# A change to a kernel

A Trainium2 kernel in raw Bass. Each change is traced through the code before it is run; then its result is given, and at the end why.

## The inputs

From the reference program:

~~~python
kernel_name = 'mk_dlrm_tower_d1_rec_r8_4334e6'
~~~

The reference program's inputs, by name, type and shape:

~~~text
dense_ctx: float32 [512, 16]
ids: int32 [512, 27]
tbl_0: float32 [125000, 128]
tbl_1: float32 [12500, 128]
tbl_2: float32 [12500, 128]
tbl_3: float32 [1250, 128]
tbl_4: float32 [12500, 128]
tbl_5: float32 [1000, 128]
tbl_6: float32 [12500, 128]
tbl_7: float32 [1250, 128]
tbl_8: float32 [1250, 128]
tbl_9: float32 [12500, 128]
tbl_10: float32 [1000, 128]
tbl_11: float32 [12500, 128]
tbl_12: float32 [1000, 128]
tbl_13: float32 [1250, 128]
tbl_14: float32 [12500, 128]
tbl_15: float32 [1250, 128]
tbl_16: float32 [1250, 128]
tbl_17: float32 [1250, 128]
tbl_18: float32 [1250, 128]
tbl_19: float32 [12500, 128]
tbl_20: float32 [1250, 128]
tbl_21: float32 [1250, 128]
tbl_22: float32 [1250, 128]
tbl_23: float32 [1000, 128]
tbl_24: float32 [1000, 128]
tbl_25: float32 [1000, 128]
tbl_26: float32 [1250, 128]
W_top1: float32 [367, 512]
b_top1: float32 [512]
W_top2: float32 [512, 256]
b_top2: float32 [256]
W_top3: float32 [256, 1]
~~~

## The kernel

This version passes the check below.

~~~python
import concourse.bass as bass
from concourse import mybir
from contextlib import ExitStack
def dlrm_tower(nc, dense_rows, ids, picked_ids, gathered_tables, picked_tables,
               w1_chunks, b1_cols, w2, b2_cols, w3_cols, out):
    fp32 = mybir.dt.float32
    fp32r = mybir.dt.float32r
    i32 = mybir.dt.int32
    ALU = mybir.AluOpType
    ACT = mybir.ActivationFunctionType
    P = 128
    FG = len(gathered_tables)
    FP, B = picked_ids.shape
    F = FG + FP
    D = gathered_tables[0].shape[1]
    T = B // P
    S = 4
    G = P // S
    QUADS = [list(range(f, min(f + 4, FG))) for f in range(0, FG, 4)]
    NQ = len(QUADS)
    GB = 4
    GU = 2 * GB
    U = G // GU
    J = F - 1
    DN = dense_rows.shape[0]
    NB = F // WIDTH
    NC = len(CHUNKS)
    PAIR_ROWS = [sum(WIDTH * (end - first) for b, first, end in chunk) for chunk in CHUNKS]
    ROWS = PAIR_ROWS[:NC - 1] + [PAIR_ROWS[NC - 1] + DN]
    N1 = w2.shape[0] // P
    N2 = w2.shape[1] // P
    ORDER = [0, 2, 1, 3]
    V = P
    CH = [t.shape[0] // V for t in picked_tables]
    CM = max(CH)
    WARM_UP = 10
    BY_ACT = [2] * FP
    HOT_SPLIT = 3
    PAUSE = 448
    TABLES = 3
    RING = 10
    DUE = [2, 3, 4, 5, 7, 8, 9, 10, 11]
    DURING_PICKS = len(DUE)
    ctx = ExitStack()
    with ctx:
        def sb(name, shape, dt=fp32):
            return ctx.enter_context(nc.sbuf_tensor(name, shape, dt))
        def pb(name, shape, dt=fp32):
            return ctx.enter_context(nc.psum_tensor(name, shape, dt))
        def sem(name):
            return ctx.enter_context(nc.semaphore(name))
        ids_sb = sb("ids_sb", [P, T, FG], i32)
        pick_ids = sb("pick_ids", [V, TABLES, B], i32)
        row_int = sb("row_int", [V, 2, CM], i32)
        row_no = sb("row_no", [V, 2, CM])
        table = sb("table", [V, TABLES, CM, D])
        parts = sb("parts", [V, 2, 2, CM, D], fp32r)
        hot = sb("hot", [V, 2, CM, B], fp32r)
        ident = sb("ident", [P, P])
        pause = sb("pause", [P, PAUSE])
        rows = sb("rows", [P, RING, 4, D])
        ET = sb("ET", [P, T, G, F, S])
        gram = sb("gram", [S * J, 2, S, F, G])
        zT = sb("zT", [P, T, NC, P])
        w1_sb = sb("w1_sb", [P, NC, N1 * P])
        w2_sb = sb("w2_sb", [P, N1, N2 * P])
        w3_sb = sb("w3_sb", [P, N2])
        b1_sb = sb("b1_sb", [P, N1])
        b2_sb = sb("b2_sb", [P, N2])
        h1 = sb("h1", [P, N1, P])
        h2 = sb("h2", [P, N2, P])
        y_sb = table[0:1, 0, 0:B // D, :].rearrange("o a d -> o (a d)")
        psT = pb("psT", [P, 2, 4, P])
        psG = pb("psG", [P, 2, 2, 512])
        psH = pb("psH", [P, 2, 4, P])
        def h1_psum(t, n):
            return psG[:, n // 2, n % 2, 0:P] if t == T - 1 else psH[:, n // 2, n % 2, :]
        def h2_psum(t, n):
            return psH[:, n, 2, :] if t == T - 1 else psH[:, 0, 2 + n, :]
        def y_psum(t):
            return psH[0:1, 0 if t == T - 1 else 1, 3, :]
        psP = psG[:, :, 0, :]
        psN = psH[:, 1, 0, 0:2 * CM].rearrange("p (x c) -> p x c", x=2)
        blocks = nc.dram_tensor("pair_blocks", (T, NB, S, J, WIDTH * G), fp32, kind="Internal").ap()
        ids_in = sem("ids_in")
        paused = sem("paused")
        ident_zero = sem("ident_zero")
        ident_ready = sem("ident_ready")
        w1_in = sem("w1_in")
        w2_in = sem("w2_in")
        small_in = sem("small_in")
        dense_in = sem("dense_in")
        gathered = [[sem(f"gathered_{t}_{q}") for q in range(NQ)] for t in range(T)]
        pick_ids_in = [sem(f"pick_ids_in_{k}") for k in range(FP)]
        row_int_ready = sem("row_int_ready")
        row_no_ready = sem("row_no_ready")
        table_in = [sem(f"table_in_{k}") for k in range(FP)]
        distance_ready = sem("distance_ready")
        last_hot_ready = sem("last_hot_ready")
        hot_ready = sem("hot_ready")
        high_ready = sem("high_ready")
        first_half_ready = sem("first_half_ready")
        low_ready = sem("low_ready")
        filled = sem("filled")
        picked = sem("picked")
        picked_out = sem("picked_out")
        et_dve = sem("et_dve")
        et_act = sem("et_act")
        multiplied = sem("multiplied")
        gram_dve = sem("gram_dve")
        gram_act = sem("gram_act")
        blocks_out = [sem(f"blocks_out_{t}") for t in range(T)]
        chunk_in = [[sem(f"chunk_in_{t}_{c}") for c in range(NC)] for t in range(T)]
        l1_done = sem("l1_done")
        l2_done = sem("l2_done")
        l3_done = sem("l3_done")
        h1_dve = sem("h1_dve")
        h1_act = sem("h1_act")
        h2_dve = sem("h2_dve")
        h2_act = sem("h2_act")
        y_ready = sem("y_ready")
        out_done = sem("out_done")
        def write_blocks(eng, t, s):
            src = gram[s:S * J:S, t % 2, s, :, :].rearrange("i (b j) g -> i b (j g)", b=NB)
            eng.dma_start(blocks[t, :, s, :, :].rearrange("b i x -> i b x"), src).then_inc(blocks_out[t], 16)
        def read_pairs(eng, t, c):
            r = 0
            for b, first, end in CHUNKS[c]:
                n = WIDTH * (end - first)
                src = blocks[t, b, :, first:end, :].rearrange("s i (j g) -> (i j) s g", g=G)
                eng.dma_start(zT[r:r + n, t, c, :].rearrange("r (s g) -> r s g", s=S), src).then_inc(chunk_in[t][c], 16)
                r += n
        def row_number(k, c):
            return row_no[:, int(CH[k] != min(CH)), c:c + 1]
        BY_DVE = [n >= DURING_PICKS and n % 2 == 0 for n in range(T * NQ)]
        def wait_copied(eng, n):
            if sum(BY_DVE[:n]):
                eng.wait_ge(et_dve, sum(BY_DVE[:n]))
            if n - sum(BY_DVE[:n]):
                eng.wait_ge(et_act, n - sum(BY_DVE[:n]))
        def quad_views(n):
            fs = QUADS[n % NQ]
            return (ET[:, n // NQ, :, fs[0]:fs[-1] + 1, :],
                    psT[:, n % 2, 0:len(fs), :].rearrange("d f (s g) -> d g f s", s=S))
        def unit_views(m, bank):
            t, u = divmod(m, U)
            g = GU * u + GB * bank
            return (gram[:, t % 2, :, :, g:g + GB].rearrange("p s j g -> p g j s"),
                    psG[0:S * J, m % 2, bank, 0:GB * S * F].rearrange("p (g j s) -> p g j s", j=F, s=S))
        def units(t):
            return [("unit", U * t + u) for u in range(U)]
        def quads(a, b):
            return [("quad", n) for n in range(a, b)]
        def mlp(t):
            return [("layer1", t), ("layer2", t), ("layer2_end", t)]
        steps = units(0) + quads(9, 10) + units(1) + quads(10, 12) + mlp(0) + units(2)
        steps += quads(12, 13) + [("layer3", 0)] + quads(13, 14) + mlp(1) + quads(14, 16) + [("layer3", 1)] + units(3)
        steps += mlp(2) + [("chunk", 0), ("layer3", T - 2), ("chunk", 1), ("chunk", 2),
("chunk", 3), ("relu1", T - 1), ("layer2", T - 1), ("layer3", T - 1)]
        block = ctx.enter_context(nc.Block())
        @block.sync
        def _(sp):
            sp.dma_start(ids_sb[:, :, :], ids).then_inc(ids_in, 16)
            for k in range(FP):
                if k >= TABLES:
                    sp.wait_ge(hot_ready, 2 * (k - TABLES + 1))
                    sp.wait_ge(last_hot_ready, sum(BY_ACT[:k - TABLES + 1]))
                if k >= 1:
                    sp.dma_start(pick_ids[:, k % TABLES, :], picked_ids[k].partition_broadcast(V)
                                 ).then_inc(pick_ids_in[k], 16)
                if k >= TABLES:
                    sp.wait_ge(low_ready, k - TABLES + 1)
                sp.dma_start(table[:, k % TABLES, 0:CH[k], :],
                             picked_tables[k].rearrange("(p c) d -> p c d", c=CH[k])).then_inc(table_in[k], 16)
            sp.dma_start(w1_sb[:, :, :], w1_chunks).then_inc(w1_in, 16)
            sp.dma_start(zT[PAIR_ROWS[NC - 1]:ROWS[NC - 1], :, NC - 1, :],
                         dense_rows.rearrange("k (t p) -> k t p", p=P)).then_inc(dense_in, 16)
            sp.dma_start(w2_sb[:, :, :], w2.rearrange("(k p) n -> p k n", p=P)).then_inc(w2_in, 16)
            sp.dma_start(b1_sb[:, :], b1_cols).then_inc(small_in, 16)
            sp.dma_start(b2_sb[:, :], b2_cols).then_inc(small_in, 16)
            sp.dma_start(w3_sb[:, :], w3_cols).then_inc(small_in, 16)
            for t in range(T):
                sp.wait_ge(gram_dve, U * (t + 1))
                sp.wait_ge(gram_act, U * (t + 1))
                for x in range(S if t < T - 1 else S // 2):
                    write_blocks(sp, t, x)
                sp.wait_ge(blocks_out[t], 16 * S)
                for c in range(NC) if t < T - 1 else (0, 2):
                    read_pairs(sp, t, c)
            sp.wait_ge(y_ready, T)
            sp.dma_start(out.rearrange("b o -> o b"), y_sb[:, :]).then_inc(out_done, 16)
            sp.wait_ge(out_done, 16)
        @block.gpsimd
        def _(pool):
            pool.memset(ident[:, :], 0.0).then_inc(ident_zero, 1)
            pool.wait_ge(ident_zero, 1)
            pool.affine_select(out=ident[:, :], in_=ident[:, :], compare_op=ALU.not_equal, fill=1.0, base=0,
                               pattern=[[-1, P]], channel_multiplier=1).then_inc(ident_ready, 1)
            for x, chunks in enumerate((min(CH), max(CH))):
                pool.iota(row_int[:, x, :], pattern=[[1, CM]], base=0, channel_multiplier=chunks
                          ).then_inc(row_int_ready, 1)
            pool.wait_ge(ids_in, 16)
            pauses = 0
            for n in range(T * NQ):
                t, q = divmod(n, NQ)
                if n >= RING:
                    pool.wait_ge(filled, n - RING + 1)
                for x, f in enumerate(QUADS[q]):
                    pool.indirect_dma_start(
                        out=rows[:, n % RING, x, :], out_offset=None, in_=gathered_tables[f],
                        in_offset=bass.IndirectOffsetOnAxis(ap=ids_sb[:, t, f:f + 1], axis=0),
                    ).then_inc(gathered[t][q], 16)
                    if pauses:
                        pool.wait_ge(paused, pauses)
                    pool.memset(pause[:, :], 0.0).then_inc(paused, 1)
                    pauses += 1
            pool.wait_ge(blocks_out[T - 1], 16 * S)
            read_pairs(pool, T - 1, 3)
            read_pairs(pool, T - 1, 1)
        @block.tensor
        def _(pe):
            def transposes(n):
                t, q = divmod(n, NQ)
                pe.wait_ge(gathered[t][q], 16 * len(QUADS[q]))
                if n >= 2:
                    wait_copied(pe, n - 1)
                for x, f in enumerate(QUADS[q]):
                    last = pe.transpose(psT[:, n % 2, x, :], rows[:, n % RING, x, :], ident[:, :])
                last.then_inc(filled, 1)
            def pick(k):
                if k >= 2:
                    pe.wait_ge(picked_out, k - 1)
                for x, ready in enumerate((high_ready, low_ready)):
                    if k == 0 and x == 0:
                        pe.wait_ge(first_half_ready, 1)
                    else:
                        pe.wait_ge(ready, k + 1)
                    for c in range(CH[k]):
                        if k == 0 and x == 0 and c == CH[k] // 2:
                            pe.wait_ge(high_ready, 1)
                        if x == 0:
                            own = CH[k] - BY_ACT[k]
                            if c < own:
                                pe.wait_ge(hot_ready, 2 * k + (1 if c < HOT_SPLIT else 2))
                            else:
                                pe.wait_ge(last_hot_ready, sum(BY_ACT[:k]) + c - own + 1)
                        last = pe.matmul(psP[:, k % 2, :], parts[:, k % 2, x, c, :], hot[:, k % 2, c, :],
                                         start=x == 0 and c == 0, stop=x == 1 and c == CH[k] - 1)
                last.then_inc(picked, 1)
            def product_unit(m):
                t, u = divmod(m, U)
                if u == 0:
                    wait_copied(pe, NQ * (t + 1))
                if m == 0:
                    pe.wait_ge(picked_out, FP)
                for x in range(GU):
                    if x % GB == 0 and m >= 2:
                        pe.wait_ge(gram_dve if x == 0 else gram_act, m - 1)
                    group = ET[:, t, GU * u + x, :, :].rearrange("d f s -> d (f s)")
                    o = psG[0:S * J, m % 2, x // GB, S * F * (x % GB):S * F * (x % GB + 1)]
                    last = pe.matmul(o, group[:, 0:S * J], group, start=True, stop=True)
                    if (x + 1) % GB == 0:
                        last.then_inc(multiplied, 1)
            def layer1(t):
                for c in range(NC):
                    pe.wait_ge(chunk_in[t][c], 16 * len(CHUNKS[c]))
                if t == 0:
                    pe.wait_ge(w1_in, 16)
                    pe.wait_ge(dense_in, 16)
                else:
                    pe.wait_ge(y_ready, t)
                for n in range(N1):
                    for c in range(NC):
                        last = pe.matmul(psH[:, n // 2, n % 2, :], w1_sb[0:ROWS[c], c, P * n:P * (n + 1)],
                                         zT[0:ROWS[c], t, c, :], start=c == 0, stop=c == NC - 1)
                    if n % 2 == 1:
                        last.then_inc(l1_done, 1)
            def last_layer1(c):
                if c == 0:
                    pe.wait_ge(gram_dve, U * T)
                    pe.wait_ge(gram_act, U * T)
                pe.wait_ge(chunk_in[T - 1][c], 16 * len(CHUNKS[c]))
                for n in ORDER:
                    last = pe.matmul(psG[:, n // 2, n % 2, 0:P], w1_sb[0:ROWS[c], c, P * n:P * (n + 1)],
                                     zT[0:ROWS[c], T - 1, c, :], start=c == 0, stop=c == NC - 1)
                    if c == NC - 1:
                        last.then_inc(l1_done, 1)
            def layer2(t, outputs):
                if t == 0:
                    pe.wait_ge(w2_in, 16)
                if t < T - 1:
                    pe.wait_ge(h1_dve, 2 * (t + 1))
                if t < T - 1:
                    order = [(k, n) for n in outputs for k in range(N1)]
                else:
                    order = [(k, n) for n in outputs for k in ORDER]
                first, end = order[0][0], order[-1][0]
                for k, n in order:
                    pe.wait_ge(h1_dve if k < 2 else h1_act, 2 * t + 1 + k % 2)
                    last = pe.matmul(h2_psum(t, n), w2_sb[:, k, P * n:P * (n + 1)], h1[:, k, :],
                                     start=k == first, stop=k == end)
                    if k == end:
                        last.then_inc(l2_done, 1)
            def layer3(t):
                if t == 0:
                    pe.wait_ge(small_in, 48)
                for k in range(N2):
                    if k == 1 and t == T - 1:
                        pe.wait_ge(h2_act, 1)
                    else:
                        pe.wait_ge(h2_dve, N2 * t + k + 1)
                    last = pe.matmul(y_psum(t), w3_sb[:, k:k + 1], h2[:, k, :], start=k == 0, stop=k == N2 - 1)
                last.then_inc(l3_done, 1)
            pe.wait_ge(ident_ready, 1)
            for x in range(WARM_UP):
                pe.matmul(psH[:, 0, 0, :], ident[:, :], ident[:, :], start=True, stop=True)
            for x in range(FP):
                pick(x)
                for n in range(DURING_PICKS):
                    if DUE[n] == x:
                        transposes(n)
            for step, x in steps:
                if step == "unit":
                    product_unit(x)
                elif step == "quad":
                    transposes(x)
                elif step == "layer1":
                    layer1(x)
                elif step == "layer2":
                    layer2(x, range(1 if x < T - 1 else N2))
                elif step == "layer2_end":
                    layer2(x, range(1, N2))
                elif step == "layer3":
                    layer3(x)
                elif step == "chunk":
                    last_layer1(x)
        @block.vector
        def _(dve):
            def quad_copy(n):
                if BY_DVE[n]:
                    dve.wait_ge(filled, n + 1)
                    dve.tensor_copy(*quad_views(n)).then_inc(et_dve, 1)
            def make_hot(k):
                dve.wait_ge(pick_ids_in[k], 16)
                if k >= 2:
                    dve.wait_ge(picked, k - 1)
                own = CH[k] - BY_ACT[k]
                for first, end in ((0, HOT_SPLIT), (HOT_SPLIT, own)):
                    shape = [V, end - first, B]
                    numbers = psN[:, int(CH[k] != min(CH)), first:end]
                    dve.tensor_tensor(hot[:, k % 2, first:end, :], pick_ids[:, k % TABLES, :].unsqueeze(1).to_broadcast(shape),
                                      numbers.unsqueeze(2).to_broadcast(shape), ALU.is_equal).then_inc(hot_ready, 1)
            def split_low(k):
                dve.wait_ge(high_ready, k + 1)
                dve.tensor_tensor(parts[:, k % 2, 1, 0:CH[k], :], table[:, k % TABLES, 0:CH[k], :],
                                  parts[:, k % 2, 0, 0:CH[k], :], ALU.subtract).then_inc(low_ready, 1)
            def unit_copies(m):
                if m // U >= 2:
                    dve.wait_ge(blocks_out[m // U - 2], 16 * S)
                dve.wait_ge(multiplied, 2 * m + 1)
                dve.tensor_copy(*unit_views(m, 0)).then_inc(gram_dve, 1)
            def relu1(t):
                for n in range(2):
                    dve.wait_ge(l1_done, 2 * t + 1 + (2 * n if t == T - 1 else 0))
                    dve.tensor_scalar(h1[:, n, :], h1_psum(t, n), b1_sb[:, n:n + 1], 0.0, ALU.add, ALU.max
                                      ).then_inc(h1_dve, 1)
            def relu2(t):
                if t < T - 1:
                    dve.wait_ge(l2_done, N2 * (t + 1))
                else:
                    dve.wait_ge(l2_done, N2 * t + 1)
                for n in range(N2 if t < T - 1 else 1):
                    dve.tensor_scalar(h2[:, n, :], h2_psum(t, n), b2_sb[:, n:n + 1], 0.0, ALU.add, ALU.max
                                      ).then_inc(h2_dve, 1)
            def take_y(t):
                dve.wait_ge(l3_done, t + 1)
                dve.tensor_copy(y_sb[:, P * t:P * (t + 1)], y_psum(t)).then_inc(y_ready, 1)
            dve.wait_ge(row_no_ready, 2)
            for k in range(FP):
                make_hot(k)
                split_low(k)
            dve.wait_ge(small_in, 48)
            for step, x in steps:
                if step == "unit":
                    unit_copies(x)
                elif step == "quad":
                    quad_copy(x)
                elif step in ("layer1", "relu1"):
                    relu1(x)
                elif step == "layer2_end" or step == "layer2" and x == T - 1:
                    relu2(x)
                elif step == "layer3":
                    take_y(x)
        @block.scalar
        def _(act):
            def quad_copy(n):
                if not BY_DVE[n]:
                    act.wait_ge(filled, n + 1)
                    act.copy(*quad_views(n)).then_inc(et_act, 1)
            def pick_copy(k):
                act.wait_ge(picked, k + 1)
                act.copy(ET[:, :, :, FG + k, :], psP[:, k % 2, :].rearrange("d (t s g) -> d t g s", t=T, s=S)
                         ).then_inc(picked_out, 1)
            def split_high(k):
                act.wait_ge(table_in[k], 16)
                if k >= 2:
                    act.wait_ge(picked, k - 1)
                half = CH[k] // 2
                if k == 0:
                    act.copy(parts[:, k % 2, 0, 0:half, :], table[:, k % TABLES, 0:half, :]).then_inc(first_half_ready, 1)
                    act.copy(parts[:, k % 2, 0, half:CH[k], :], table[:, k % TABLES, half:CH[k], :]).then_inc(high_ready, 1)
                else:
                    act.copy(parts[:, k % 2, 0, 0:CH[k], :], table[:, k % TABLES, 0:CH[k], :]).then_inc(high_ready, 1)
            def make_last_hot(k):
                act.wait_ge(pick_ids_in[k], 16)
                chunks = range(CH[k] - BY_ACT[k], CH[k])
                for c in chunks:
                    act.activation(hot[:, k % 2, c, :], pick_ids[:, k % TABLES, :], ACT.Abs, bias=row_number(k, c),
                                   scale=-1.0).then_inc(distance_ready, 1)
                for x, c in enumerate(chunks):
                    act.wait_ge(distance_ready, sum(BY_ACT[:k]) + x + 1)
                    act.activation(hot[:, k % 2, c, :], hot[:, k % 2, c, :], ACT.Relu, bias=1.0, scale=-1.0
                                   ).then_inc(last_hot_ready, 1)
            def unit_copies(m):
                if m // U >= 2:
                    act.wait_ge(blocks_out[m // U - 2], 16 * S)
                act.wait_ge(multiplied, 2 * m + 2)
                act.copy(*unit_views(m, 1)).then_inc(gram_act, 1)
                if m == U * T - 1:
                    act.wait_ge(gram_act, U * T)
                    act.wait_ge(gram_dve, U * T)
                    for x in range(S // 2, S):
                        write_blocks(act, T - 1, x)
            def relu1(t):
                for n in range(2, 4):
                    act.wait_ge(l1_done, 2 * t + 2 + (2 * (n - 2) if t == T - 1 else 0))
                    act.activation(h1[:, n, :], h1_psum(t, n), ACT.Relu, bias=b1_sb[:, n:n + 1]).then_inc(h1_act, 1)
            def last_relu2():
                act.wait_ge(l2_done, N2 * T)
                act.activation(h2[:, 1, :], h2_psum(T - 1, 1), ACT.Relu, bias=b2_sb[:, 1:2]).then_inc(h2_act, 1)
            act.dma_start(pick_ids[:, 0, :], picked_ids[0].partition_broadcast(V)).then_inc(pick_ids_in[0], 16)
            act.wait_ge(row_int_ready, 2)
            act.copy(row_no[:, :, :], row_int[:, :, :]).then_inc(row_no_ready, 1)
            act.copy(psN, row_int[:, :, :]).then_inc(row_no_ready, 1)
            act.wait_ge(row_no_ready, 2)
            split_high(0)
            make_last_hot(0)
            for x in range(FP):
                if x + 1 < FP:
                    split_high(x + 1)
                    make_last_hot(x + 1)
                pick_copy(x)
                for n in range(DURING_PICKS):
                    if DUE[n] == x:
                        quad_copy(n)
            act.wait_ge(small_in, 48)
            for step, x in steps:
                if step == "unit":
                    unit_copies(x)
                elif step == "quad":
                    quad_copy(x)
                elif step in ("layer1", "relu1"):
                    relu1(x)
                elif step == "layer2" and x == T - 1:
                    last_relu2()
def feature_order(sizes, picked):
    by_size = sorted(range(len(sizes)), key=lambda f: (-sizes[f], f))
    gather, pick = by_size[:-picked], by_size[-picked:]
    return gather, pick[::-1]
def chunk_rows(features, n_dense):
    n = len(features)
    def pair(i, j):
        a, b = sorted((features[i], features[j]))
        return a * n - a * (a + 1) // 2 + b - a - 1 if i < j else -1
    chunks = [[pair(i, j) for b, first, end in chunk for i in range(first, end)
               for j in range(WIDTH * b, WIDTH * (b + 1))] for chunk in CHUNKS]
    chunks[-1] += [n * (n - 1) // 2 + x for x in range(n_dense)]
    return [c + [-1] * (128 - len(c)) for c in chunks]
PICKED = 12
WIDTH = 9
CHUNKS = [[(2, 0, 14)], [(1, 0, 14)], [(0, 0, 8), (1, 14, 17)], [(2, 14, 26)]]
def kernel(**inputs):
    import numpy as np
    import concourse.bacc as bacc
    from concourse.bass_utils import run_bass_kernel_spmd
    def columns(v):
        return np.ascontiguousarray(np.asarray(v).reshape(-1, 128).T)
    ids = np.asarray(inputs["ids"])
    n_dense = inputs["dense_ctx"].shape[1]
    gather, pick = feature_order([inputs[f"tbl_{f}"].shape[0] for f in range(ids.shape[1])], PICKED)
    w1 = np.asarray(inputs["W_top1"])
    w1_chunks = np.zeros((128, len(CHUNKS), w1.shape[1]), w1.dtype)
    for c, chunk in enumerate(chunk_rows(gather + pick, n_dense)):
        for p, row in enumerate(chunk):
            if row >= 0:
                w1_chunks[p, c] = w1[row]
    arrays = {
        "in_dense": np.ascontiguousarray(np.asarray(inputs["dense_ctx"]).T),
        "in_ids": np.ascontiguousarray(ids[:, gather].reshape(-1, 128, len(gather)).transpose(1, 0, 2)),
        "in_picked_ids": np.ascontiguousarray(ids[:, pick].T),
        "in_w1": w1_chunks,
        "in_b1": columns(inputs["b_top1"]),
        "in_w2": np.ascontiguousarray(inputs["W_top2"]),
        "in_b2": columns(inputs["b_top2"]),
        "in_w3": columns(inputs["W_top3"]),
    }
    for f in gather + pick:
        table = np.asarray(inputs[f"tbl_{f}"])
        if f in pick:
            table = np.concatenate([table, np.zeros((-len(table) % 128, table.shape[1]), table.dtype)])
        arrays[f"in_tbl_{f}"] = np.ascontiguousarray(table)
    nc = bacc.Bacc("TRN2", target_bir_lowering=False, num_devices=1)
    aps = {name: nc.dram_tensor(name, a.shape, mybir.dt.from_np(a.dtype), kind="ExternalInput").ap()
           for name, a in arrays.items()}
    out = nc.dram_tensor("out_y", (ids.shape[0], 1), mybir.dt.float32, kind="ExternalOutput").ap()
    dlrm_tower(nc, aps["in_dense"], aps["in_ids"], aps["in_picked_ids"],
               [aps[f"in_tbl_{f}"] for f in gather], [aps[f"in_tbl_{f}"] for f in pick],
               aps["in_w1"], aps["in_b1"], aps["in_w2"], aps["in_b2"], aps["in_w3"], out)
    r = run_bass_kernel_spmd(nc, [arrays], core_ids=[0])
    return r.results[0]["out_y"]
~~~

## The check

Each version is built for the chip and then run in the instruction-level simulator with its race detector on. The run must end, and the outputs must be finite and agree with the reference within bounds. A version can fail by a data race, a semaphore race, a deadlock, NaN or inf, wrong values, a read of memory that it has not written, or a refusal by the build. The simulator fills memory that was never written with NaN and refuses most reads of bytes that still belong to an earlier tile.

## Change 1, to the kernel above

~~~diff
--- before.py
+++ after.py
@@ -60,7 +60,7 @@
         pause = sb("pause", [P, PAUSE])
         rows = sb("rows", [P, RING, 4, D])
         ET = sb("ET", [P, T, G, F, S])
-        gram = sb("gram", [S * J, 2, S, F, G])
+        gram = sb("gram", [P, 2, S, F, G])
         zT = sb("zT", [P, T, NC, P])
         w1_sb = sb("w1_sb", [P, NC, N1 * P])
         w2_sb = sb("w2_sb", [P, N1, N2 * P])
@@ -81,7 +81,7 @@
             return psH[0:1, 0 if t == T - 1 else 1, 3, :]
         psP = psG[:, :, 0, :]
         psN = psH[:, 1, 0, 0:2 * CM].rearrange("p (x c) -> p x c", x=2)
-        blocks = nc.dram_tensor("pair_blocks", (T, NB, S, J, WIDTH * G), fp32, kind="Internal").ap()
+        blocks = nc.dram_tensor("pair_blocks", (T, NB, S, P // S, WIDTH * G), fp32, kind="Internal").ap()
         ids_in = sem("ids_in")
         paused = sem("paused")
         ident_zero = sem("ident_zero")
@@ -121,7 +121,7 @@
         y_ready = sem("y_ready")
         out_done = sem("out_done")
         def write_blocks(eng, t, s):
-            src = gram[s:S * J:S, t % 2, s, :, :].rearrange("i (b j) g -> i b (j g)", b=NB)
+            src = gram[s:P:S, t % 2, s, :, :].rearrange("i (b j) g -> i b (j g)", b=NB)
             eng.dma_start(blocks[t, :, s, :, :].rearrange("b i x -> i b x"), src).then_inc(blocks_out[t], 16)
         def read_pairs(eng, t, c):
             r = 0
@@ -145,7 +145,7 @@
         def unit_views(m, bank):
             t, u = divmod(m, U)
             g = GU * u + GB * bank
-            return (gram[:, t % 2, :, :, g:g + GB].rearrange("p s j g -> p g j s"),
+            return (gram[0:S * J, t % 2, :, :, g:g + GB].rearrange("p s j g -> p g j s"),
                     psG[0:S * J, m % 2, bank, 0:GB * S * F].rearrange("p (g j s) -> p g j s", j=F, s=S))
         def units(t):
             return [("unit", U * t + u) for u in range(U)]
~~~

### Trace

1. The diff, hunk by hunk.
   - `gram` grows from S*J partitions to P = 128 partitions; the free shape [2, S, F, G] is unchanged.
   - The DRAM tensor `blocks` takes P // S = 32 rows in its fourth dim instead of J.
   - `write_blocks` reads partitions s, s+4, ... up to P instead of up to S*J.
   - `unit_views` restricts the copy destination to partitions 0:S*J.
   - No semaphore, wait or PSUM bank changes.

2. Sizes. CHUNKS use blocks b = 0, 1, 2 with WIDTH 9, so NB = F // 9 = 3. The last chunk's `(2, 14, 26)` ends at 26, which fits J = F - 1 = 26 and F = 27. Then S*J = 104, P // S = 32, and G = 32. FP = PICKED = 12, so FG = 15 and NQ = 4. T*NQ = 16 matches `quads(14, 16)` as the last, so T = 4 and B = 512. U = G // GU = 32 // 8 = 4.

3. Space. `gram` takes 2*4*27*32*4 = 27648 bytes per partition before and after, because allocation reserves the free bytes on all 128 partitions. SBUF growth is therefore zero. `blocks` in DRAM becomes 4*3*4*32*288 fp32 elements, about 1.8 MB, which is small.

4. Shapes in `write_blocks`. `gram[s:P:S, ...]` for s = 0 gives partitions 0, 4, ..., 124, which is 32. For s = 3 it gives 3, 7, ..., 127, again 32. The destination `blocks[t, :, s, :, :]` is [3, 32, 288], rearranged to [32, 3, 288]. The source is [32, 3, 288] after `"i (b j) g -> i b (j g)"` with 27 = 3*9 and 9*32 = 288. The shapes agree. The partition step comes from dim 0 alone, and the stride of 4 was already there with 26 rows.

5. Who writes partitions 104 to 127 of `gram`? The only writers are the two engines' `unit_copies`, through `unit_views`, whose destination is now `gram[0:S * J, ...]`, partitions 0 to 103. No memset or DMA writes `gram`. For s = 0, rows i = 26..31 are partitions 104, 108, ..., 124, all unwritten. The same holds for s = 1, 2, 3. So each `write_blocks` DMA reads six partitions whose bytes no instruction has written, over 3*288 elements each.

6. Does an earlier tensor's data lie there? `gram` has its own context allocation, and `ctx` keeps every tensor until the end, so no earlier allocation released these bytes. The simulator fills such memory with NaN, and the check names "a read of memory that it has not written" as a failure. Is a DMA source included in that? The check states no exemption for DMA. A plain fp32 copy moves the NaN bytes into `blocks` rows 26..31.

7. Does the NaN reach an output? `read_pairs` takes `blocks[t, b, :, first:end, :]` with ends 14, 14, 8, 17 and 26. The greatest index read is 25, so rows 26..31 are never loaded into `zT`. Values in `zT`, and so in y, come from written rows. The arithmetic stays right; the exposure is the DMA's read of unwritten SBUF itself, plus any finite check on that transfer.

8. Ordering. `sp.wait_ge(gram_dve, U * (t + 1))` and its `gram_act` partner cover every write to partitions 0..103 before the DMAs. The extra partitions have no writer, so there is no new race. Reuse of slot t % 2 still waits for `blocks_out[m // U - 2]` at 64, matching four DMAs of 16. For t = 3, SP writes x = 0, 1 and ACT writes x = 2, 3, again 64 in total. Deadlock is not introduced.

9. Other operands. `unit_views` yields destination [104, 4, 27, 4] and source `psG[0:S * J, ...]` of the same shape; the start partition is 0 on both. `blocks` indexing in `read_pairs` with `"s i (j g) -> (i j) s g"` merges i (stride 288) and j (stride 32, 9 of them): 9*32 = 288, so the merge still holds. The s stride becomes 32*288 and is separate. As for DMA spread, the Trainium skill's page on DMA says the engine count divides the slowest dim: 32 rows admit 16 where 26 admit 13. That is the evident motive, and it alters no result.

10. Weighing. Addresses, shapes, waits and the values used all close. One fault remains: the first `write_blocks(sp, 0, 0)`, on every schedule, reads partitions 104..124 of `gram`, never written. The NaN never reaches y, so a report of NaN in the output is unlikely, though a finite check on the transfer could name it as NaN. The forecast is a failure as a read of unwritten memory, with a remaining chance that a copy of unused bytes is tolerated.

Verdict before the run: it reads memory that it has not written, or goes out of bounds (chance of passing: 13 in 100).

### Result

The version read memory that it had not written, or went out of bounds.

~~~text
RuntimeError: Attempt to read data for sbuf tensor gram (id: 17) accessed memory that's partially uninitialized
~~~

## Trying a fix

Step 5 found this fault: the "partially uninitialized" tensor `gram` is written on partitions 0 to 103 only. A repair must write 104 to 127 before `write_blocks`; one Vector memset of the aligned range `96:P`, awaited by both copying engines, keeps the 32-row DMAs.

~~~diff
--- before.py
+++ after.py
@@ -87,4 +87,5 @@
         ident_zero = sem("ident_zero")
         ident_ready = sem("ident_ready")
+        gram_zero = sem("gram_zero")
         w1_in = sem("w1_in")
         w2_in = sem("w2_in")
@@ -376,4 +377,5 @@
                 dve.wait_ge(l3_done, t + 1)
                 dve.tensor_copy(y_sb[:, P * t:P * (t + 1)], y_psum(t)).then_inc(y_ready, 1)
+            dve.memset(gram[96:P, :, :, :, :].rearrange("p x s j g -> p (x s j g)"), 0.0).then_inc(gram_zero, 1)
             dve.wait_ge(row_no_ready, 2)
             for k in range(FP):
@@ -381,4 +383,5 @@
                 split_low(k)
             dve.wait_ge(small_in, 48)
+            dve.wait_ge(gram_zero, 1)
             for step, x in steps:
                 if step == "unit":
@@ -455,4 +458,5 @@
                         quad_copy(n)
             act.wait_ge(small_in, 48)
+            act.wait_ge(gram_zero, 1)
             for step, x in steps:
                 if step == "unit":
~~~

The memset covers both slots, 6912 elements on each of 32 partitions. It overlaps partitions 96 to 103 of the unit copies, so both engines wait for `gram_zero` before their first one; every DMA waits for those copies. No SBUF is added and one semaphore is. The memset waits for nothing, so no deadlock can arise from it. The remaining risk is a fault that the first refusal hid, such as one in the 32-row transfers. Chance of passing: 92 in 100.

The patched version passed the check.

The run confirms that the written range closes the unwritten read and that the added waits neither race nor deadlock; it was not run on a chip. The patch cures the fault and keeps the 32-row transfers. The zeros it writes reach only rows of `blocks` that `read_pairs` never loads, so they answer the check and change nothing in y. "A repair must write 104 to 127" holds only if the 32 rows are kept: a source that stops at `S * J` again would also remove the unwritten read. Both waits cover the overlap at partitions 96 to 103. It gives up Vector work on 6912 elements per partition. "every DMA waits for those copies" is too wide: the `write_blocks` DMAs do, while the table loads, for example, do not.

## Why change 1 failed

The check's own text decides the case: it refuses a read of memory that the version has not written, and the run shows that it holds for this transfer. Before the change `gram[s:S * J:S, ...]` stopped where the unit copies stop, so the waits on `gram_dve` and `gram_act` covered all that was read.

No value of y depends on the added rows. By the code a chip would copy stale bytes into rows of `blocks` that nobody loads, so only the checker objects; a chip was not run.

The trace in hindsight. The forecast was right, and step 5 decided it. Recounting gives 27648 bytes for `gram`, four blocks DMAs of 16 making 64, and 16 against 13 engines, as stated.

The result settles the doubt in step 6, whether a DMA source counts as a read: it does, and the report came as an unwritten read, not as the NaN report that step 10 left open. Step 7's finding that rows 26 to 31 never reach `zT` stands from the code. The patched version passed, so the first fault hid no second one that this check finds.

To carry over. When a DMA's source is widened, list the writers of the added bytes; under this check they must be written before they are read, even if nobody uses the result.
